# A change to a kernel

A Trainium2 kernel in raw Bass. Each change is traced through the code before it is run; then its result is given, and at the end why.

## The inputs

From the reference program:

~~~python
kernel_name = 'mk_adj_resnorm_d2_adj_r2_e33d61'
~~~

The reference program's inputs, by name, type and shape:

~~~text
x: float32 [1354, 256]
adj: int32 [1354, 1354]
L0_gnn_weight: float32 [256, 256]
L1_gnn_in_W: float32 [256, 256]
L1_gnn_in_b: float32 [256]
L1_gnn_out_W: float32 [256, 256]
L1_gnn_out_b: float32 [256]
L1_gnn_r_W: float32 [256, 768]
L1_gnn_r_b: float32 [256]
L1_gnn_z_W: float32 [256, 768]
L1_gnn_z_b: float32 [256]
L1_gnn_h_W: float32 [256, 768]
L1_gnn_h_b: float32 [256]
L1_gnn_o1_W: float32 [256, 256]
L1_gnn_o1_b: float32 [256]
L1_gnn_o2_W: float32 [256, 256]
L1_gnn_o2_b: float32 [256]
~~~

## The kernel

This version passes the check below. Parts that the changes do not touch are left out, as marked.

~~~python
from contextlib import ExitStack
import concourse.bass as bass
from concourse import mybir
ALU = mybir.AluOpType
ACT = mybir.ActivationFunctionType
AX_X = mybir.AxisListType.X
AX_XY = mybir.AxisListType.XY
F32 = mybir.dt.float32
F16 = mybir.dt.float16
I32 = mybir.dt.int32
P = 128
STEPS = 5
EPS = 1e-5
LO = 2048.0
# ... lines 15 to 17 left out
def gated_graph_net(nc: bass.Bass, x, adj, w0, in_W, in_b, out_W, out_b, r_W, r_b, z_W, z_b,
                    h_W, h_b, o1_W, o1_b, o2_W, o2_b, out):
    N, D = x.shape
    NC = -(-N // P)
    NF = N // P
    H = D // P
    TW = 512
    TILES = [(a, min(TW, N - a)) for a in range(0, N, TW)]
    NT = len(TILES)
    CPT = TW // P
    KC = 3 * H
    M6 = 3 * H
    G = M6 * P
    assert H == 2 and NT == 3 and r_W.shape == (D, 3 * D)
    def rows(c):
        return min(P, N - c * P)
    def chunks(t):
        return range(t * CPT, min((t + 1) * CPT, NC))
    def column_runs(t):
        c0, c1 = chunks(t)[0], chunks(t)[-1] + 1
        return [(P, c0, min(c1, NF))] + ([(rows(NF), NF, c1)] if c1 > NF else [])
    with ExitStack() as ctx:
        def sb(name, shape, dt=F32):
            return ctx.enter_context(nc.sbuf_tensor(name, shape, dt))
        def sem(name):
            return ctx.enter_context(nc.semaphore(name))
        A = sb("A", [P, NC, N], F16)
        AT = sb("AT", [P, NC, N], F16)
        X = sb("X", [P, NC, D])
        SnH = sb("SnH", [P, NC, D], F16)
        SnL = sb("SnL", [P, NC, D], F16)
        Sm = sb("Sm", [P, H, N])
        Wh = sb("Wh", [P, KC, G], F16)
        Wl = sb("Wl", [P, KC, G], F16)
        Wp = sb("Wp", [P, KC, G], F16)
        Oh = sb("Oh", [P, 2 * H, D], F16)
        Ol = sb("Ol", [P, 2 * H, D], F16)
        Op = sb("Op", [P, 2 * H, D], F16)
        ident = sb("ident", [P, P])
        ident16 = sb("ident16", [P, P], F16)
        b_gate = sb("b_gate", [P, M6])
        b_o1 = sb("b_o1", [P, H])
        b_o2 = sb("b_o2", [P, D])
        v_gate = sb("v_gate", [P, 2, M6])
        rdeg = sb("rdeg", [P, NC])
        cdeg = sb("cdeg", [P, NC])
        cdeg_parts = sb("cdeg_parts", [P, NC, NC])
        norm = sb("norm", [P, NC])
# ... lines 66 to 81 stand in the diff
        act_mem = sb("act_mem", [P, 4 * H * TW])
        gR, gZ, gH = (act_mem[:, q * H * TW:(q + 1) * H * TW].rearrange("p (k n) -> p k n", k=H)
                      for q in range(3))
        rs_mem = act_mem[:, 3 * H * TW:4 * H * TW].bitcast(F16).rearrange("p (s k n) -> p s k n", s=2, k=H)
        rsH, rsL = rs_mem[:, 0], rs_mem[:, 1]
        relu = act_mem[:, 0:NC * D].rearrange("p (c d) -> p c d", c=NC)
        XHL = act_mem[:, 0:NC * D].bitcast(F16).rearrange("p (s c d) -> p s c d", s=2, c=NC)
        gt_mem = sb("gt_mem", [P, 4 * G])
        gT = gt_mem[:, :].rearrange("p (k g) -> p k g", k=4)
        XB = gt_mem[:, 0:NC * D].rearrange("p (c d) -> p c d", c=NC)
        sf_mem = sb("sf_mem", [P, 2 * N])
# ... lines 93 to 100 stand in the diff
        io_W = act_mem[:, NC * D:NC * D + 4 * D].rearrange("p (w k m) -> p w k m", w=2, k=H)
        o_W = Dc[:, 0:4 * D].rearrange("p (w k m) -> p w k m", w=2, k=H)
        deg_rows = nc.dram_tensor("deg_rows", [2, N], F32).ap()
        ps = ctx.enter_context(nc.psum_tensor("ps", [P, 8, TW], F32))
        def ps16(b):
            return ps[:, b, :].bitcast(F16)
# ... lines 107 to 112 left out
        bias_in = sem("bias_in")
# ... lines 114 to 123 left out
        w_scale = sem("w_scale")
        v_sum = sem("v_sum")
        v_ready = sem("v_ready")
        x_hi = sem("x_hi")
        x_lo = sem("x_lo")
        at_psA = sem("at_psA")
        at_psB = sem("at_psB")
        at_sbA = sem("at_sbA")
        at_sbB = sem("at_sbB")
# ... lines 133 to 140 stand in the diff
        norm_ready = sem("norm_ready")
# ... lines 142 to 149 stand in the diff
        mv_ready = sem("mv_ready")
        clip_ready = sem("clip_ready")
        norm_root = sem("norm_root")
        std_ready = sem("std_ready")
        rstd_ready = sem("rstd_ready")
        x1_ready = sem("x1_ready")
        job_ps = sem("job_ps")
        w_hi = sem("w_hi")
        w_lo = sem("w_lo")
        w_p = sem("w_p")
        sm_ready = sem("sm_ready")
        deg_out = sem("deg_out")
        deg_in = sem("deg_in")
# ... lines 163 to 169 left out
        gate_pre = [sem(f"{g}_pre") for g in "rzh"]
# ... lines 171 to 175 left out
        s_hi = sem("s_hi")
        s_lo = sem("s_lo")
        tn_ps = sem("tn_ps")
        tn_hi = sem("tn_hi")
# ... lines 180 to 186 stand in the diff
        y2_ready = sem("y2_ready")
        st2_ready = sem("st2_ready")
        mv2_ready = sem("mv2_ready")
        std2_ready = sem("std2_ready")
        rstd2_ready = sem("rstd2_ready")
        out_ready = sem("out_ready")
# ... lines 193 to 200 stand in the diff
            g = [i for i, (a, b) in enumerate(XG) if a <= c < b][0]
            return g + 1 + (XG[g][1] > NF)
        def x_runs(g):
            a, b = XG[g]
            return [(P, a, min(b, NF))] + ([(rows(NF), NF, b)] if b > NF else [])
        def split_count(job):
            return 2 + [j for j in JOBS if j[0] != "state"].index(job) + 1
# ... lines 208 to 212 left out
        def _(sp):
            for g, (a, b) in enumerate(XG):
                full = min(b, NF)
                sp.dma_start(X[:, a:full, :], x[a * P:full * P, :].rearrange("(c p) d -> p c d", p=P)) \
                  .then_inc(x_in[g], 16)
                if full < b:
                    sp.dma_start(X[0:rows(full), full, :], x[full * P:N, :]).then_inc(x_in[g], 16)
# ... lines 220 to 236 left out
            sp.dma_start(Dr[:, :], deg_rows[0:1, :].to_broadcast([P, N])).then_inc(deg_in, 16)
            sp.wait_ge(job_ps, JOBS.index(("outw", 0)) + 1)
            sp.dma_start(Dc[:, :], deg_rows[1:2, :].to_broadcast([P, N])).then_inc(deg_in, 16)
            writes = 0
            for t in range(NT):
                a, b = chunks(t)[0], chunks(t)[-1] + 1
                full = min(b, NF)
                sp.wait_ge(out_ready, b)
# ... lines 245 to 247 left out
                if full < b:
                    sp.dma_start(out[full * P:N, :], XB[0:rows(full), full, :]).then_inc(out_written, 16)
# ... lines 250 to 252 left out
        def _(pool):
# ... lines 254 to 257 left out
            def load_rows(c):
                pool.dma_start(A[0:rows(c), c, :], adj[c * P:c * P + rows(c), :]).then_inc(adj_in[c], 16)
# ... lines 260 to 269 left out
            def lowered(n, w, hi):
                pool.wait_ge(w_hi, n)
                nc.gpsimd.tensor_scalar(w, hi, 1.0 / LO, None, ALU.mult).then_inc(w_p, 1)
# ... lines 273 to 282 left out
            pool.wait_ge(job_ps, len(JOBS))
            pool.wait_ge(bias_in, 16 * 7)
            for c in range(NC):
                r = rows(c)
                pool.wait_ge(x1_ready, c + 1)
# ... lines 288 to 290 left out
        def _(pe):
            mm = nc.tensor.matmul
            def adj_transposes(j):
                rj = rows(j)
                pe.wait_ge(adj_in[j], 16)
                if j >= 1:
# ... lines 297 to 300 left out
                    elif 4 <= kc < KC:
                        pe.wait_ge(w_lo, kc - 3)
# ... lines 303 to 344 left out
            for t in range(NT):
                row_products(NC - 1, [(0, t), (1, t)]).then_inc(sum_done, 1)
            pe.wait_ge(w0_in, 16)
            pe.wait_ge(at_sbA, NC)
# ... lines 349 to 361 stand in the diff
                             start=(k == 0), stop=(k == H - 1))
                ins.then_inc(l0_done, 1)
            pe.wait_ge(io_in, 16 * 4)
            pe.wait_ge(gate_T, 4)
            for j, (kind, k) in enumerate(JOBS):
                b = PAIRS[j % 4]
                if j < 4:
                    pe.wait_ge(relu_ready, L0_READ[j])
# ... lines 370 to 376 stand in the diff
                        for m in range(H):
                            ins = mm(ps[:, b + hf, 0:G // 2], io_W[:, w, m, kh * P:(kh + 1) * P],
                                     gT[:, w * H + m, hf * G // 2:(hf + 1) * G // 2],
                                     start=(m == 0), stop=(m == H - 1))
                elif kind == "outw":
                    for w in range(2):
                        for kk in range(H):
                            for m in range(H):
                                ins = nc.tensor.transpose(
                                    ps[:, b + w, kk * D + m * P:kk * D + (m + 1) * P],
                                    o_W[:, w, m, kk * P:(kk + 1) * P], ident[:, :])
                else:
                    for c in chunks(k):
                        r = rows(c)
                        pe.wait_ge(x1_ready, c + 1)
                        for hf in range(H):
# ... lines 393 to 400 stand in the diff
                    adjacency = AT if g < H else A
                    f = (g % H) * P
                    if drained is not None and g % H == 0:
                        pe.wait_ge(uv_hi, drained + g // H)
                        pe.wait_ge(uv_lo, drained + g // H)
                    for k in ks:
                        r = rows(k)
                        for part in (SnH, SnL):
                            ins = mm(ps[:, AGG + g, 0:n], part[0:r, k, f:f + P], adjacency[0:r, k, a:a + n],
                                     start=(first and k == ks[0] and part is SnH),
                                     stop=(last and k == ks[-1] and part is SnL))
                    if last and g % H == H - 1:
                        ins.then_inc(agg_done, 1)
            def gate_products(t, q, m, kcs, first, last):
                a, n = TILES[t]
                col = (q * H + m) * P
                for kc in kcs:
# ... lines 418 to 423 left out
                    for w, v in ((Wh, hi), (Wl, hi), (Wp, lo)):
                        ins = mm(ps[:, BANK[t][q] + m, 0:n], w[:, kc, col:col + P], v,
                                 start=(first and kc == kcs[0] and w is Wh),
                                 stop=(last and kc == kcs[-1] and w is Wp))
                return ins
            def state_transposes(t, hi_ready, lo_ready):
                for i, (part, ready) in enumerate(((SfH, hi_ready), (SfL, lo_ready))):
                    pe.wait_ge(*ready)
                    for c in chunks(t):
                        r = rows(c)
                        for hf in range(H):
                            at = (c % CPT) * D + hf * P
# ... lines 436 to 471 stand in the diff
                neighbours(2, range(NC), True, True, 6 * st + 3)
                pe.wait_ge(uv_hi, 6 * st + 5)
                pe.wait_ge(uv_lo, 6 * st + 5)
                state_transposes(0, (s_hi, NT * st + 4), (s_lo, NT * st + 4))
                gates(1, st)
                pe.wait_ge(tn_hi, 4 * st + 5)
# ... lines 478 to 484 stand in the diff
                a, n = TILES[t]
                for m in range(H):
                    for kk in range(H):
                        for w, v in ((Oh, SfH), (Ol, SfH), (Op, SfL)):
                            ins = mm(ps[:, O1_BANK[t] + m, 0:n], w[:, kk, m * P:(m + 1) * P],
                                     v[:, kk, a:a + n], start=(kk == 0 and w is Oh),
                                     stop=(kk == H - 1 and w is Op))
                ins.then_inc(o1_done, 1)
            def out2(t):
                pe.wait_ge(t_hi, t + 1)
                pe.wait_ge(t_lo, t + 1)
                for c in chunks(t):
# ... lines 497 to 505 stand in the diff
            out1(0)
            out1(1)
            pe.wait_ge(s_hi, NT * STEPS + 3)
            pe.wait_ge(s_lo, NT * STEPS + 3)
            out1(2)
            out2(0)
            pe.wait_ge(tanh_ready, 4)
# ... lines 513 to 515 left out
        def _(act):
            def copy(o, i, scale=1.0):
                return nc.scalar.activation(o, i, ACT.Copy, scale=scale)
            with nc.allow_non_contiguous_dma(reason="biases become columns, once"):
                for q, b in enumerate((r_b, z_b, h_b)):
                    act.dma_start(b_gate[:, q * H:(q + 1) * H], b.rearrange("(k p) -> p k", p=P)) \
                       .then_inc(bias_in, 16)
                act.dma_start(b_o1[:, :], o1_b.rearrange("(k p) -> p k", p=P)).then_inc(bias_in, 16)
            for i, b in enumerate((in_b, out_b)):
                act.dma_start(b_in[:, i, :], b.rearrange("(a d) -> a d", a=1).to_broadcast([P, D])) \
                   .then_inc(bias_in, 16)
            act.dma_start(b_o2[:, :], o2_b.rearrange("(a d) -> a d", a=1).to_broadcast([P, D])).then_inc(bias_in, 16)
            def x_high(g):
                for r, a, b in x_runs(g):
                    copy(XHL[0:r, 0, a:b, :], X[0:r, a:b, :], xscale[0:r, 0:1]).then_inc(x_hi, 1)
# ... lines 531 to 542 left out
            def gate_sixth(kc):
                act.wait_ge(gate_ps, kc + 1)
                both = ps[:, 6:8, 0:G // 2]
                if kc < 4:
                    copy(gT[:, kc, :].rearrange("p (a g) -> p a g", a=2), both).then_inc(gate_T, 1)
                else:
                    if kc == 4:
                        act.wait_ge(w_scale, 4)
                    copy(Wh[:, kc, :].rearrange("p (a g) -> p a g", a=2), both, wscale[:, 0:1]).then_inc(w_hi, 1)
# ... lines 552 to 558 left out
            for j in range(NC):
                if j >= AHEAD:
                    half_transposed(j)
# ... lines 562 to 573 stand in the diff
                    nc.scalar.activation(rstd[0:r, c0:c1], newton[0:r, 0, c0:c1], ACT.Sqrt).then_inc(done, 1)
            act.wait_ge(norm_ready, 1)
            for c in range(NC):
                r = rows(c)
# ... lines 578 to 605 stand in the diff
                    act.wait_ge(agg_done, 6 * st + 2 * t + s + 1)
                    copy(UVH[:, s * H:(s + 1) * H, a:a + n], ps[:, AGG + s * H:AGG + (s + 1) * H, 0:n], 1 / LO) \
                        .then_inc(uv_hi, 1)
            def gate(t, st, q, buf, func):
                a, n = TILES[t]
                for m in range(H):
                    act.wait_ge(gate_pre[q], 2 * NT * st + 2 * t + m + 1)
                    nc.scalar.activation(buf[:, m, 0:n], buf[:, m, 0:n], func, scale=wscale[:, 1:2],
                                         bias=b_gate[:, q * H + m:q * H + m + 1]).then_inc(gate_act[q], 1)
            def gates(t, st, before_h=None):
                a, n = TILES[t]
                gate(t, st, 0, gR, ACT.Sigmoid)
                act.wait_ge(rs_m, NT * st + t + 1)
                copy(rsH[:, :, 0:n], gR[:, :, 0:n], 1 / LO).then_inc(rs_hi, 1)
                gate(t, st, 1, gZ, ACT.Sigmoid)
                if before_h:
                    before_h()
                gate(t, st, 2, gH, ACT.Tanh)
                act.wait_ge(upd, 3 * NT * st + 3 * t + 3)
                copy(SfH[:, :, a:a + n], Sm[:, :, a:a + n], 1 / LO).then_inc(s_hi, 1)
            def state_nodes(t, count):
                act.wait_ge(tn_ps, count)
                c0, full = chunks(t)[0], min(chunks(t)[-1] + 1, NF)
                nf = full - c0
                copy(SnH[:, c0:full, :], ps16(TBANK[t])[:, 0:nf * D].rearrange("p (c d) -> p c d", c=nf), LO) \
                    .then_inc(tn_hi, 1)
                if full <= chunks(t)[-1]:
                    r = rows(full)
# ... lines 634 to 639 stand in the diff
                neighbours_hi(2, st)
                state_nodes(0, 6 * st + 3)
                gates(1, st)
                gates(2, st, lambda: state_nodes(1, 6 * st + 5))
            for t in range(NT):
                a, n = TILES[t]
                act.wait_ge(o1_done, t + 1)
# ... lines 647 to 656 stand in the diff
                return nc.vector.scalar_tensor_tensor(out=o, in0=hi, scalar=-LO, in1=full,
                                                      op0=ALU.mult, op1=ALU.add)
            dve.wait_ge(id_ready, 1)
            nc.vector.tensor_copy(ident16[:, :], ident[:, :]).then_inc(id16_ready, 1)
            def scales(out2, src, done):
                tmp = out2[:, 1:2]
                nc.vector.tensor_scalar(tmp.bitcast(I32), src.bitcast(I32), EXPONENT, None, ALU.bitwise_and) \
                    .then_inc(done, 1)
                dve.wait_ge(done, 1)
                nc.vector.tensor_scalar(tmp, tmp, LEAST, 1 / TOP, ALU.max, ALU.mult).then_inc(done, 1)
                dve.wait_ge(done, 2)
                nc.vector.reciprocal(out2[:, 0:1], tmp).then_inc(done, 2)
            nc.vector.memset(AT[:, NF, :], 0.0).then_inc(at_zero, 1)
            nc.vector.memset(peak[:, :], 0.0).then_inc(x_peak, 1)
            dve.wait_ge(x_peak, 1)
            for g, (c0, c1) in enumerate(XG):
                dve.wait_ge(x_in[g], 16 * (1 + (c1 > NF)))
                full = min(c1, NF)
# ... lines 675 to 680 left out
            def half_transposed(j):
# ... lines 682 to 684 left out
                nc.vector.tensor_copy(AT[:, 6:NF, j * P:j * P + rj], four[:, :, 0:rj]).then_inc(at_sbB, 1)
                if j == 0:
                    dve.wait_ge(at_zero, 1)
                nc.vector.tensor_copy(AT[0:rl, NF, j * P:j * P + rj],
                                      ps16(7)[0:rl, (NF - 6) * P:(NF - 6) * P + rj]).then_inc(at_sbB, 1)
# ... lines 690 to 694 left out
            def x_low(g):
                dve.wait_ge(x_hi, x_parts(XG[g][0]))
                for r, a, b in x_runs(g):
                    nc.vector.scalar_tensor_tensor(out=XHL[0:r, 1, a:b, :], in0=X[0:r, a:b, :],
                                                   scalar=xscale[0:r, 0:1], in1=XHL[0:r, 0, a:b, :],
                                                   op0=ALU.mult, op1=ALU.subtract).then_inc(x_lo, 1)
# ... lines 701 to 714 left out
            def other_peaks():
                dve.wait_ge(io_in, 16 * 4)
                for i, pair in enumerate((io_W, o_W)):
                    nc.vector.tensor_reduce(peak[:, 8 + i:9 + i], pair.rearrange("p w k m -> p (w k m)"), AX_X,
                                            ALU.max, apply_absolute_value=True).then_inc(w_peak, 1)
            def weight_scale():
# ... lines 721 to 723 left out
                nc.vector.scalar_tensor_tensor(out=peak_all[:, 8:9], in0=peak_all[:, 8:9], scalar=float(D),
                                               in1=peak_all[:, 5:6], op0=ALU.mult, op1=ALU.mult).then_inc(w_max, 1)
                dve.wait_ge(w_max, 2)
# ... lines 727 to 737 stand in the diff
                    nc.vector.tensor_tensor_reduce(junk[:, :], gates_raw[:, m, w * D:(w + 1) * D], b_in[:, w, :],
                                                   wscale[:, 0:1], 0.0, ALU.mult, ALU.add, v_gate[:, w, m:m + 1]) \
                        .then_inc(v_ready, 1)
# ... lines 741 to 744 left out
            for j in range(AHEAD, NC):
                half_transposed(j)
                if j - GATES_FROM in (4, 5):
                    kc = j - GATES_FROM
                    dve.wait_ge(w_hi, kc - 3)
                    nc.vector.scalar_tensor_tensor(
                        out=Wl[:, kc, :].rearrange("p (a g) -> p a g", a=2), in0=ps[:, 6:8, 0:G // 2],
                        scalar=wscale[:, 0:1], in1=Wh[:, kc, :].rearrange("p (a g) -> p a g", a=2),
                        op0=ALU.mult, op1=ALU.subtract).then_inc(w_lo, 1)
# ... lines 754 to 757 left out
            def exact_roots(y, v, r, c0, c1):
# ... lines 759 to 764 left out
                link(nc.vector.tensor_tensor(w, y, y, ALU.mult))
                link(nc.vector.scalar_tensor_tensor(out=w, in0=w, scalar=-0.5, in1=v, op0=ALU.mult, op1=ALU.mult))
                return nc.vector.scalar_tensor_tensor(out=y, in0=w, scalar=1.5, in1=y, op0=ALU.add, op1=ALU.mult)
            dve.wait_ge(cdeg_part, NC)
            nc.vector.tensor_reduce(cdeg[:, :], cdeg_parts[:, :, :], AX_X, ALU.add).then_inc(cdeg_ready, 1)
            dve.wait_ge(cdeg_ready, 1)
            nc.vector.tensor_scalar(newton[:, 0, :], cdeg[:, :], 1.0, None, ALU.max).then_inc(clip_ready, 1)
            dve.wait_ge(norm_root, 1)
# ... lines 773 to 786 stand in the diff
                for c in cs:
                    dve.wait_ge(s_stat, c + 1)
                    nc.vector.bn_aggr(mv[0:rows(c), c, :], stats[0:rows(c), c, :]).then_inc(s_mv, 1)
                for r, c0, c1 in column_runs(t):
                    dve.wait_ge(s_mv, c1)
                    nc.vector.tensor_scalar(newton[0:r, 0, c0:c1], mv[0:r, c0:c1, 1], EPS, None, ALU.add) \
                        .then_inc(s_var, 1)
# ... lines 794 to 811 stand in the diff
                    o, hi, full = (Ol[:, :, :].rearrange("p a d -> p (a d)"), Oh[:, :, :].rearrange("p a d -> p (a d)"),
# ... lines 813 to 837 stand in the diff
                    dve.wait_ge(uv_hi, 6 * st + 2 * t + s + 1)
                    low(UVL[:, s * H:(s + 1) * H, a:a + n], UVH[:, s * H:(s + 1) * H, a:a + n],
                        ps[:, AGG + s * H:AGG + (s + 1) * H, 0:n]).then_inc(uv_lo, 1)
            def gate(t, st, q, buf):
                a, n = TILES[t]
                dve.wait_ge(gate_done[q], NT * st + t + 1)
                for m in range(H):
                    nc.vector.scalar_tensor_tensor(
                        out=buf[:, m, 0:n], in0=Dr[:, a:a + n], scalar=v_gate[:, 0, q * H + m:q * H + m + 1],
                        in1=ps[:, BANK[t][q] + m, 0:n], op0=ALU.mult, op1=ALU.add).then_inc(gate_sum, 1)
                for m in range(H):
                    dve.wait_ge(gate_sum, 6 * NT * st + 6 * t + 2 * q + m + 1)
                    nc.vector.scalar_tensor_tensor(
                        out=buf[:, m, 0:n], in0=Dc[:, a:a + n], scalar=v_gate[:, 1, q * H + m:q * H + m + 1],
                        in1=buf[:, m, 0:n], op0=ALU.mult, op1=ALU.add).then_inc(gate_pre[q], 1)
            def gates(t, st, before_h=None):
                a, n = TILES[t]
                gate(t, st, 0, gR)
                dve.wait_ge(gate_act[0], 2 * NT * st + 2 * t + 2)
                nc.vector.tensor_tensor(gR[:, :, 0:n], gR[:, :, 0:n], Sm[:, :, a:a + n], ALU.mult) \
                    .then_inc(rs_m, 1)
                dve.wait_ge(rs_hi, NT * st + t + 1)
                low(rsL[:, :, 0:n], rsH[:, :, 0:n], gR[:, :, 0:n]).then_inc(rs_lo, 1)
                gate(t, st, 1, gZ)
                if before_h:
                    before_h()
                gate(t, st, 2, gH)
                dve.wait_ge(gate_act[2], 2 * NT * st + 2 * t + 2)
                nc.vector.scalar_tensor_tensor(out=gH[:, :, 0:n], in0=gH[:, :, 0:n], scalar=LO,
                                               in1=Sm[:, :, a:a + n], op0=ALU.mult,
                                               op1=ALU.subtract).then_inc(upd, 1)
                dve.wait_ge(gate_act[1], 2 * NT * st + 2 * t + 2)
                dve.wait_ge(upd, 3 * NT * st + 3 * t + 1)
                nc.vector.tensor_tensor(gH[:, :, 0:n], gH[:, :, 0:n], gZ[:, :, 0:n], ALU.mult).then_inc(upd, 1)
                dve.wait_ge(upd, 3 * NT * st + 3 * t + 2)
                nc.vector.tensor_tensor(Sm[:, :, a:a + n], Sm[:, :, a:a + n], gH[:, :, 0:n], ALU.add) \
                    .then_inc(upd, 1)
                dve.wait_ge(s_hi, NT * st + 3 + t + 1)
                low(SfL[:, :, a:a + n], SfH[:, :, a:a + n], Sm[:, :, a:a + n]).then_inc(s_lo, 1)
            def state_nodes(t, count):
                dve.wait_ge(tn_ps, count)
                c0, full = chunks(t)[0], min(chunks(t)[-1] + 1, NF)
                nf = full - c0
                b = ps16(TBANK[t] + 1)
                nc.vector.tensor_copy(SnL[:, c0:full, :], b[:, 0:nf * D].rearrange("p (c d) -> p c d", c=nf)) \
                    .then_inc(tn_lo, 1)
# ... lines 884 to 895 stand in the diff
                gates(1, st)
# ... lines 897 to 907 stand in the diff
                    bank, at = (2, 0, 4)[t] + (c % CPT) // 2, (c % 2) * D
# ... lines 909 to 919 stand in the diff
                last_norm(t)
_INS = ['x', 'adj', 'L0_gnn_weight', 'L1_gnn_in_W', 'L1_gnn_in_b', 'L1_gnn_out_W', 'L1_gnn_out_b',
        'L1_gnn_r_W', 'L1_gnn_r_b', 'L1_gnn_z_W', 'L1_gnn_z_b', 'L1_gnn_h_W', 'L1_gnn_h_b',
        'L1_gnn_o1_W', 'L1_gnn_o1_b', 'L1_gnn_o2_W', 'L1_gnn_o2_b']
def kernel(**inputs):
# ... lines 925 to 930 left out
    for name in _INS:
        a = _np.ascontiguousarray(inputs[name])
        arrays[f"in_{name}_dram"] = a
        args.append(nc.dram_tensor(f"in_{name}_dram", a.shape, _mybir.dt.from_np(a.dtype),
                                   kind="ExternalInput").ap())
# ... lines 936 to 940 left out
~~~

## The check

Each version is built for the chip and then run in the instruction-level simulator with its race detector on. The run must end, and the outputs must be finite and agree with the reference within bounds. A version can fail by a data race, a semaphore race, a deadlock, NaN or inf, wrong values, a read of memory that it has not written, or a refusal by the build. The simulator fills memory that was never written with NaN and refuses most reads of bytes that still belong to an earlier tile.

## Change 1, to the kernel above

~~~diff
--- before.py
+++ after.py
@@ -66,16 +66,18 @@
         stats = sb("stats", [P, NC, 6])
         mv = sb("mv", [P, NC, 2])
         rstd = sb("rstd", [P, NC])
+        shift = sb("shift", [P, NC])
         newton = sb("newton", [P, 2, NC])
         peak = sb("peak", [P, 10])
         peak_all = sb("peak_all", [P, 10])
         junk = sb("junk", [P, D])
         xscale = sb("xscale", [P, 2])
-        wscale = sb("wscale", [P, 2])
+        wscale = sb("wscale", [P, 3])
         uv = sb("uv", [P, 4 * N])
         UVH = uv[:, 0:2 * N].bitcast(F16).rearrange("p (k n) -> p k n", k=2 * H)
         UVL = uv[:, 2 * N:4 * N].bitcast(F16).rearrange("p (k n) -> p k n", k=2 * H)
         gates_raw = uv[:, 0:3 * H * 3 * D].rearrange("p (k m) -> p k m", k=3 * H)
+        b_in = uv[:, 9 * H * D:9 * H * D + 2 * D].rearrange("p (w d) -> p w d", w=2)
         Tm = uv[:, 0:2 * N].rearrange("p (k n) -> p k n", k=H)
         TH = uv[:, 2 * N:3 * N].bitcast(F16).rearrange("p (k n) -> p k n", k=H)
         TL = uv[:, 3 * N:4 * N].bitcast(F16).rearrange("p (k n) -> p k n", k=H)
@@ -93,8 +95,6 @@
         SfH = sf_mem[:, 0:N].bitcast(F16).rearrange("p (k n) -> p k n", k=H)
         SfL = sf_mem[:, N:2 * N].bitcast(F16).rearrange("p (k n) -> p k n", k=H)
         w0_sb = sf_mem[:, 0:2 * D].rearrange("p (k m) -> p k m", k=H)
-        b_in = SnL[:, :, :].rearrange("p c d -> p (c d)")[:, 0:4 * D].bitcast(F32) \
-            .rearrange("p (w d) -> p w d", w=2)
         Dr = sb("Dr", [P, N])
         Dc = sb("Dc", [P, N])
         row_copy = Dr[:, 0:N // 2].bitcast(F16)
@@ -133,8 +133,7 @@
         gate_ps = sem("gate_ps")
         gate_T = sem("gate_T")
         sum_done = sem("sum_done")
-        sum_act = sem("sum_act")
-        sum_dve = sem("sum_dve")
+        sum_read = sem("sum_read")
         l0_done = sem("l0_done")
         rdeg_ready = sem("rdeg_ready")
         cdeg_ready = sem("cdeg_ready")
@@ -142,8 +141,8 @@
         relu_ready = sem("relu_ready")
         res_ready = sem("res_ready")
         stat_ready = sem("stat_ready")
-        agg_ready = sem("agg_ready")
-        agg2_ready = sem("agg2_ready")
+        mv_part = sem("mv_part")
+        mv2_part = sem("mv2_part")
         norm_exact = sem("norm_exact")
         x_peak_part = sem("x_peak_part")
         w_max = sem("w_max")
@@ -180,7 +179,7 @@
         tn_lo = sem("tn_lo")
         o1_done = sem("o1_done")
         tanh_ready = sem("tanh_ready")
-        tm_ready = sem("tm_ready")
+        shift_ready = sem("shift_ready")
         t_hi = sem("t_hi")
         t_lo = sem("t_lo")
         o2_done = sem("o2_done")
@@ -193,8 +192,8 @@
         out_written = sem("out_written")
         AHEAD, GATES_FROM = 3, 4
         L0_BANK = [(6 + c) % 8 for c in range(NC)]
-        JOBS = [("outw", 0), ("fuse", 0), ("state", 0), ("fuse", 1), ("state", 1), ("fuse", 2),
-                ("state", 2), ("fuse", 3)]
+        JOBS = [("outw", 0), ("fuse", 0), ("fuse", 1), ("state", 0), ("fuse", 2), ("state", 1),
+                ("fuse", 3), ("state", 2)]
         PAIRS = [2, 4, 6, 0]
         L0_READ = [6, 8, 10, NC]
         def x_parts(c):
@@ -349,13 +348,11 @@
             pe.wait_ge(at_sbB, 2 * NC)
             for c in range(NC):
                 r = rows(c)
-                if c == 0:
-                    pe.wait_ge(sum_act, 1)
-                elif c == CPT:
-                    pe.wait_ge(sum_dve, 1)
-                elif c == 6:
-                    pe.wait_ge(sum_act, 2)
-                elif c >= 8:
+                if c % CPT == 0:
+                    pe.wait_ge(sum_read, c // CPT + 1)
+                if c == 4 + 2:
+                    pe.wait_ge(sum_read, 3)
+                if c >= 8:
                     pe.wait_ge(relu_ready, c - 7)
                 for k in range(H):
                     ins = mm(ps[0:r, L0_BANK[c], 0:D], Sm[:, k, c * P:c * P + r], w0_sb[:, k, :],
@@ -370,7 +367,7 @@
                 elif JOBS[j - 4][0] != "state":
                     pe.wait_ge(w_lo, split_count(JOBS[j - 4]))
                 else:
-                    pe.wait_ge(sm_ready, JOBS[j - 4][1] + 1)
+                    pe.wait_ge(s_hi, JOBS[j - 4][1] + 1)
                 if kind == "fuse":
                     w, kh = divmod(k, H)
                     for hf in range(2):
@@ -393,8 +390,8 @@
                             ins = nc.tensor.transpose(ps[:, b + hf, (c % CPT) * P:(c % CPT) * P + r],
                                                       X[0:r, c, hf * P:(hf + 1) * P], ident[0:r, 0:r])
                 ins.then_inc(job_ps, 1)
-            pe.wait_ge(w_lo, split_count(JOBS[-1]))
-            pe.wait_ge(sm_ready, NT)
+            pe.wait_ge(s_hi, 2)
+            pe.wait_ge(w_lo, split_count(("fuse", 3)))
             def neighbours(t, ks, first, last, drained=None):
                 a, n = TILES[t]
                 for g in range(2 * H):
@@ -436,36 +433,40 @@
                             ins = nc.tensor.transpose(ps16(TBANK[t] + i)[0:r, at:at + P],
                                                       part[:, hf, c * P:c * P + r], ident16[:, :])
                     ins.then_inc(tn_ps, 1)
-            def gates(t, st, between=None):
+            def gates(t, st):
                 for q in range(2):
                     for m in range(H):
                         ins = gate_products(t, q, m, range(KC), True, True)
                     ins.then_inc(gate_done[q], 1)
-                if between:
-                    between()
                 if t < 2:
                     pe.wait_ge(gate_pre[0], 2 * NT * st + 2 * t + 2)
                 else:
                     pe.wait_ge(gate_pre[1], 2 * NT * st + 2 * t)
                 for m in range(H):
                     gate_products(t, 2, m, range(2 * H), True, False)
+                if t == 2:
+                    state_transposes(1, (s_hi, NT * st + 5), (s_lo, NT * st + 5))
+                    pe.wait_ge(gate_pre[1], 2 * NT * st + 2 * t + 2)
                 pe.wait_ge(rs_hi, NT * st + t + 1)
                 pe.wait_ge(rs_lo, NT * st + t + 1)
                 for m in range(H):
                     ins = gate_products(t, 2, m, range(2 * H, KC), False, True)
                 ins.then_inc(gate_done[2], 1)
             with pe.Fori(0, STEPS) as st:
+                pe.wait_ge(tn_hi, 4 * st + 1)
+                pe.wait_ge(tn_lo, 4 * st + 1)
+                neighbours(0, range(0, CPT), True, False)
                 pe.wait_ge(tn_hi, 4 * st + 2)
                 pe.wait_ge(tn_lo, 4 * st + 2)
-                neighbours(0, range(0, 2 * CPT - 2), True, False)
+                neighbours(0, range(CPT, 2 * CPT - 2), False, False)
                 state_transposes(2, (s_hi, NT * st + 3), (s_lo, NT * st + 3))
                 neighbours(0, range(2 * CPT - 2, 2 * CPT), False, False)
                 pe.wait_ge(tn_hi, 4 * st + 4)
                 pe.wait_ge(tn_lo, 4 * st + 4)
                 neighbours(0, range(2 * CPT, NC), False, True)
                 neighbours(1, range(NC), True, True, 6 * st + 1)
-                pe.wait_ge(w_p, split_count(JOBS[-1]))
-                pe.wait_ge(w_lo, split_count(JOBS[-1]))
+                pe.wait_ge(w_p, split_count(("fuse", 3)))
+                pe.wait_ge(w_lo, split_count(("fuse", 3)))
                 pe.wait_ge(uv_hi, 6 * st + 2)
                 pe.wait_ge(uv_lo, 6 * st + 2)
                 gates(0, st)
@@ -478,7 +479,7 @@
                 pe.wait_ge(tn_lo, 4 * st + 5)
                 pe.wait_ge(uv_hi, 6 * st + 6)
                 pe.wait_ge(uv_lo, 6 * st + 6)
-                gates(2, st, lambda: state_transposes(1, (s_hi, NT * st + 5), (s_lo, NT * st + 5)))
+                gates(2, st)
             O1_BANK = (0, 4, 6)
             O2_BANK = (2, 0, 4)
             def out1(t):
@@ -497,9 +498,9 @@
                     r = rows(c)
                     bank, at = O2_BANK[t] + (c % CPT) // 2, (c % 2) * D
                     for kk in range(H):
-                        for v, w in ((TH, Oh), (TH, Ol), (TL, Op)):
+                        for v, w in ((TH, Oh), (TH, Ol), (TL, Oh)):
                             ins = mm(ps[0:r, bank, at:at + D], v[:, kk, c * P:c * P + r], w[:, H + kk, :],
-                                     start=(kk == 0 and w is Oh), stop=(kk == H - 1 and w is Op))
+                                     start=(kk == 0 and w is Oh and v is TH), stop=(kk == H - 1 and v is TL))
                     ins.then_inc(o2_done, 1)
             pe.wait_ge(tn_hi, 4 * STEPS + 2)
             pe.wait_ge(tn_lo, 4 * STEPS + 2)
@@ -562,12 +563,12 @@
                 if 0 <= j - GATES_FROM < KC:
                     gate_sixth(j - GATES_FROM)
                 row_sums(j)
+            for t in range(NT):
+                a, n = TILES[t]
+                act.wait_ge(sum_done, t + 1)
+                copy(Sm[:, :, a:a + n], ps[:, 2 * t:2 * t + 2, 0:n]).then_inc(sum_read, 1)
             act.wait_ge(clip_ready, 1)
             nc.scalar.activation(norm[:, :], newton[:, 0, :], ACT.Sqrt).then_inc(norm_root, 1)
-            for t in (0, 2):
-                a, n = TILES[t]
-                act.wait_ge(sum_done, t + 1)
-                copy(Sm[:, :, a:a + n], ps[:, 2 * t:2 * t + 2, 0:n]).then_inc(sum_act, 1)
             def roots(t, mv_done, done):
                 for r, c0, c1 in column_runs(t):
                     act.wait_ge(mv_done, t + 1 + (c1 > NF))
@@ -578,28 +579,40 @@
                 act.wait_ge(l0_done, c + 1)
                 nc.scalar.activation(relu[0:r, c, :], ps[0:r, L0_BANK[c], 0:D],
                                      ACT.Relu, scale=norm[0:r, c:c + 1]).then_inc(relu_ready, 1)
-                if c == 2 * CPT - 1:
-                    roots(0, mv_ready, std_ready)
-            for j, (kind, k) in enumerate(JOBS):
+            def weights_high(kind, k):
+                j = JOBS.index((kind, k))
                 b = PAIRS[j % 4]
-                if kind == "state":
-                    a, n = TILES[k]
-                    if k < 2:
-                        roots(k + 1, mv_ready, std_ready)
-                        cs = chunks(k)
-                        act.wait_ge(x1_ready, cs[-1] + 1)
-                        copy(SnH[:, cs[0]:cs[-1] + 1, :], X[:, cs[0]:cs[-1] + 1, :], LO).then_inc(tn_hi, 1)
-                    act.wait_ge(job_ps, j + 1)
-                    copy(SfH[:, :, a:a + n], ps[:, b:b + 2, 0:n]).then_inc(s_hi, 1)
-                    copy(Sm[:, :, a:a + n], ps[:, b:b + 2, 0:n], LO).then_inc(sm_ready, 1)
-                elif kind == "fuse":
-                    act.wait_ge(job_ps, j + 1)
-                    copy(Wh[:, k, :].rearrange("p (a g) -> p a g", a=2), ps[:, b:b + 2, 0:G // 2],
-                         wscale[:, 0:1]).then_inc(w_hi, 1)
+                act.wait_ge(job_ps, j + 1)
+                if kind == "fuse":
+                    o, full = Wh[:, k, :].rearrange("p (a g) -> p a g", a=2), ps[:, b:b + 2, 0:G // 2]
                 else:
-                    act.wait_ge(job_ps, j + 1)
-                    copy(Oh[:, :, :].rearrange("p a d -> p (a d)"),
-                         ps[:, b:b + 2, :].rearrange("p a n -> p (a n)"), wscale[:, 0:1]).then_inc(w_hi, 1)
+                    o, full = (Oh[:, :, :].rearrange("p a d -> p (a d)"),
+                               ps[:, b:b + 2, :].rearrange("p a n -> p (a n)"))
+                copy(o, full, wscale[:, 0:1]).then_inc(w_hi, 1)
+            def first_nodes(t):
+                cs = chunks(t)
+                act.wait_ge(x1_ready, cs[-1] + 1)
+                copy(SnH[:, cs[0]:cs[-1] + 1, :], X[:, cs[0]:cs[-1] + 1, :], LO).then_inc(tn_hi, 1)
+            def first_features(t):
+                j = JOBS.index(("state", t))
+                b = PAIRS[j % 4]
+                a, n = TILES[t]
+                act.wait_ge(job_ps, j + 1)
+                copy(Sm[:, :, a:a + n], ps[:, b:b + 2, 0:n], LO).then_inc(sm_ready, 1)
+                copy(SfH[:, :, a:a + n], ps[:, b:b + 2, 0:n]).then_inc(s_hi, 1)
+            weights_high("outw", 0)
+            roots(0, mv_ready, std_ready)
+            weights_high("fuse", 0)
+            first_nodes(0)
+            weights_high("fuse", 1)
+            first_features(0)
+            roots(1, mv_ready, std_ready)
+            weights_high("fuse", 2)
+            first_nodes(1)
+            first_features(1)
+            roots(2, mv_ready, std_ready)
+            weights_high("fuse", 3)
+            first_features(2)
             def neighbours_hi(t, st):
                 a, n = TILES[t]
                 for s in range(2):
@@ -634,6 +647,7 @@
                     copy(SnH[0:r, full, :], ps16(TBANK[t])[0:r, nf * D:(nf + 1) * D], LO).then_inc(tn_hi, 1)
             with act.Fori(0, STEPS) as st:
                 state_nodes(2, 6 * st + 1)
+                act.wait_ge(v_ready, 2 * M6)
                 neighbours_hi(0, st)
                 neighbours_hi(1, st)
                 gates(0, st)
@@ -647,10 +661,15 @@
                 for m in range(H):
                     nc.scalar.activation(Tm[:, m, a:a + n], ps[:, (0, 4, 6)[t] + m, 0:n], ACT.Tanh,
                                          scale=wscale[:, 1:2], bias=b_o1[:, m:m + 1]).then_inc(tanh_ready, 1)
-                act.wait_ge(tm_ready, t + 1)
-                copy(TH[:, :, a:a + n], Tm[:, :, a:a + n], 1 / LO).then_inc(t_hi, 1)
+                act.wait_ge(tanh_ready, 2 * t + 2)
+                copy(TH[:, :, a:a + n], Tm[:, :, a:a + n], LO).then_inc(t_hi, 1)
             for t in range(NT):
                 roots(t, mv2_ready, std2_ready)
+                for c in chunks(t):
+                    r = rows(c)
+                    act.wait_ge(shift_ready, t + 1 + (c >= NF))
+                    nc.scalar.activation(XB[0:r, c, :], XB[0:r, c, :], ACT.Identity, scale=rstd[0:r, c:c + 1],
+                                         bias=shift[0:r, c:c + 1]).then_inc(out_ready, 1)
         @block.vector
         def _(dve):
             def low(o, hi, full):
@@ -727,11 +746,11 @@
                 nc.vector.tensor_reduce(peak_all[:, 4:5], peak_all[:, 5:10], AX_X, ALU.max).then_inc(w_max, 1)
                 dve.wait_ge(w_max, 3)
                 scales(wscale, peak_all[:, 4:5], w_scale)
-            def bias_vectors(i):
-                if i == 0:
-                    dve.wait_ge(bias_in, 16 * 7)
-                    dve.wait_ge(w_scale, 4)
-                for n in range(4 * i, 4 * i + 4):
+                nc.vector.tensor_scalar(wscale[:, 2:3], wscale[:, 1:2], 1.0 / LO, None, ALU.mult).then_inc(w_scale, 1)
+            def bias_vectors():
+                dve.wait_ge(bias_in, 16 * 7)
+                dve.wait_ge(w_scale, 5)
+                for n in range(2 * M6):
                     w, m = divmod(n, M6)
                     if n:
                         dve.wait_ge(v_ready, n)
@@ -773,14 +792,8 @@
             exact_roots(norm, newton, P, 0, NC).then_inc(norm_exact, 1)
             dve.wait_ge(norm_exact, 1)
             nc.vector.tensor_scalar(norm[:, :], norm[:, :], xscale[:, 1:2], None, ALU.mult).then_inc(norm_ready, 1)
-            bias_vectors(0)
-            dve.wait_ge(sum_done, 2)
-            a, n = TILES[1]
-            nc.vector.tensor_copy(Sm[:, :, a:a + n], ps[:, 2:4, 0:n]).then_inc(sum_dve, 1)
-            bias_vectors(1)
-            bias_vectors(2)
-            def layer_norm(t, src, dst, sems):
-                s_stat, s_mv, s_var, s_std, s_rstd, s_out = sems
+            def moments(t, src, sems):
+                s_stat, s_mv, s_var, s_std, s_rstd = sems
                 cs = chunks(t)
                 for c in cs:
                     nc.vector.bn_stats(stats[0:rows(c), c, :], src[0:rows(c), c, :]).then_inc(s_stat, 1)
@@ -794,18 +807,18 @@
                 for r, c0, c1 in column_runs(t):
                     dve.wait_ge(s_std, t + 1 + (c1 > NF))
                     exact_roots(rstd, newton, r, c0, c1).then_inc(s_rstd, 1)
-                for c in cs:
-                    r = rows(c)
-                    dve.wait_ge(s_rstd, t + 1 + (c >= NF))
-                    nc.vector.tensor_scalar(dst[0:r, c, :], src[0:r, c, :], mv[0:r, c, 0:1], rstd[0:r, c:c + 1],
-                                            ALU.subtract, ALU.mult).then_inc(s_out, 1)
             def first_norm(t):
                 dve.wait_ge(res_ready, chunks(t)[-1] + 1)
-                layer_norm(t, X, X, (stat_ready, agg_ready, mv_ready, std_ready, rstd_ready, x1_ready))
-            def fused_low(j, k):
-                b = PAIRS[j % 4]
-                dve.wait_ge(w_hi, split_count(JOBS[j]))
-                if JOBS[j][0] == "fuse":
+                moments(t, X, (stat_ready, mv_part, mv_ready, std_ready, rstd_ready))
+                for c in chunks(t):
+                    r = rows(c)
+                    dve.wait_ge(rstd_ready, t + 1 + (c >= NF))
+                    nc.vector.tensor_scalar(X[0:r, c, :], X[0:r, c, :], mv[0:r, c, 0:1], rstd[0:r, c:c + 1],
+                                            ALU.subtract, ALU.mult).then_inc(x1_ready, 1)
+            def weights_low(kind, k):
+                b = PAIRS[JOBS.index((kind, k)) % 4]
+                dve.wait_ge(w_hi, split_count((kind, k)))
+                if kind == "fuse":
                     o, hi, full = (Wl[:, k, :].rearrange("p (a g) -> p a g", a=2),
                                    Wh[:, k, :].rearrange("p (a g) -> p a g", a=2), ps[:, b:b + 2, 0:G // 2])
                 else:
@@ -813,25 +826,30 @@
                                    ps[:, b:b + 2, :].rearrange("p a n -> p (a n)"))
                 nc.vector.scalar_tensor_tensor(out=o, in0=full, scalar=wscale[:, 0:1], in1=hi,
                                                op0=ALU.mult, op1=ALU.subtract).then_inc(w_lo, 1)
-            def first_state(t):
-                a, n = TILES[t]
-                if t < 2:
-                    dve.wait_ge(tn_hi, t + 1)
-                    c0, c1 = chunks(t)[0], chunks(t)[-1] + 1
-                    nc.vector.scalar_tensor_tensor(
-                        out=SnL[:, c0:c1, :], in0=X[:, c0:c1, :], scalar=LO, in1=SnH[:, c0:c1, :],
-                        op0=ALU.mult, op1=ALU.subtract).then_inc(tn_lo, 1)
-                dve.wait_ge(sm_ready, t + 1)
+            def first_nodes(t):
+                dve.wait_ge(tn_hi, t + 1)
+                c0, c1 = chunks(t)[0], chunks(t)[-1] + 1
+                nc.vector.scalar_tensor_tensor(
+                    out=SnL[:, c0:c1, :], in0=X[:, c0:c1, :], scalar=LO, in1=SnH[:, c0:c1, :],
+                    op0=ALU.mult, op1=ALU.subtract).then_inc(tn_lo, 1)
+            def first_features(t):
+                a, n = TILES[t]
                 dve.wait_ge(s_hi, t + 1)
                 low(SfL[:, :, a:a + n], SfH[:, :, a:a + n], Sm[:, :, a:a + n]).then_inc(s_lo, 1)
             first_norm(0)
-            for j, (kind, k) in enumerate(JOBS):
-                if kind == "state":
-                    if k < 2:
-                        first_norm(k + 1)
-                    first_state(k)
-                else:
-                    fused_low(j, k)
+            weights_low("outw", 0)
+            weights_low("fuse", 0)
+            first_nodes(0)
+            weights_low("fuse", 1)
+            first_norm(1)
+            first_features(0)
+            first_nodes(1)
+            weights_low("fuse", 2)
+            first_norm(2)
+            first_features(1)
+            weights_low("fuse", 3)
+            first_features(2)
+            bias_vectors()
             def neighbours_lo(t, st):
                 a, n = TILES[t]
                 for s in range(2):
@@ -884,12 +902,12 @@
                 if full <= chunks(t)[-1]:
                     r = rows(full)
                     nc.vector.tensor_copy(SnL[0:r, full, :], b[0:r, nf * D:(nf + 1) * D]).then_inc(tn_lo, 1)
-            dve.wait_ge(deg_in, 32)
-            dve.wait_ge(v_ready, 2 * M6)
             with dve.Fori(0, STEPS) as st:
                 state_nodes(2, 6 * st + 2)
                 neighbours_lo(0, st)
                 neighbours_lo(1, st)
+                dve.wait_ge(deg_in, 32)
+                dve.wait_ge(v_ready, 2 * M6)
                 gates(0, st)
                 neighbours_lo(2, st)
                 state_nodes(0, 6 * st + 4)
@@ -897,11 +915,10 @@
                 gates(2, st, lambda: state_nodes(1, 6 * st + 6))
             def split_tanh(t):
                 a, n = TILES[t]
-                dve.wait_ge(tanh_ready, 2 * t + 2)
-                nc.vector.tensor_scalar(Tm[:, :, a:a + n], Tm[:, :, a:a + n], LO, None, ALU.mult) \
-                    .then_inc(tm_ready, 1)
                 dve.wait_ge(t_hi, t + 1)
-                low(TL[:, :, a:a + n], TH[:, :, a:a + n], Tm[:, :, a:a + n]).then_inc(t_lo, 1)
+                nc.vector.scalar_tensor_tensor(out=TL[:, :, a:a + n], in0=Tm[:, :, a:a + n], scalar=LO,
+                                               in1=TH[:, :, a:a + n], op0=ALU.mult, op1=ALU.subtract) \
+                    .then_inc(t_lo, 1)
             def last_norm(t):
                 for c in chunks(t):
                     r = rows(c)
@@ -909,11 +926,16 @@
                     dve.wait_ge(o2_done, min(c // 2 * 2 + 2, NC))
                     dve.wait_ge(xb_ready, c + 1)
                     nc.vector.scalar_tensor_tensor(out=XB[0:r, c, :], in0=ps[0:r, bank, at:at + D],
-                                                   scalar=wscale[0:r, 1:2],
+                                                   scalar=wscale[0:r, 2:3],
                                                    in1=XB[0:r, c, :], op0=ALU.mult, op1=ALU.add) \
                         .then_inc(y2_ready, 1)
                 dve.wait_ge(y2_ready, chunks(t)[-1] + 1)
-                layer_norm(t, XB, XB, (st2_ready, agg2_ready, mv2_ready, std2_ready, rstd2_ready, out_ready))
+                moments(t, XB, (st2_ready, mv2_part, mv2_ready, std2_ready, rstd2_ready))
+                for r, c0, c1 in column_runs(t):
+                    dve.wait_ge(rstd2_ready, t + 1 + (c1 > NF))
+                    nc.vector.scalar_tensor_tensor(out=shift[0:r, c0:c1], in0=mv[0:r, c0:c1, 0], scalar=-1.0,
+                                                   in1=rstd[0:r, c0:c1], op0=ALU.mult, op1=ALU.mult) \
+                        .then_inc(shift_ready, 1)
             for t in range(NT):
                 split_tanh(t)
             for t in range(NT):
~~~

### Trace

1. Hunks in order.
 - `shift` [P,NC] is added, `wscale` grows to 3 columns, and `b_in` moves from `SnL` into `uv` at 9·H·D.
 - Semaphores are swapped: `sum_read`, `mv_part`, `mv2_part`, `shift_ready`.
 - `JOBS` is reordered.
 - PE: L0 waits use `sum_read`, a state pair is freed by `s_hi`, and the waits after the jobs change.
 - PE: `gates(2)` moves its transposes and adds a `gate_pre[1]` wait. `neighbours(0)` is split at `tn 4*st+1`. `out2` uses TL·Oh.
 - ACT: all three sum copies, a straight-line job order, a `v_ready` wait, an LO-scaled TH, and Identity for the last norm.
 - DVE: `wscale[:,2:3]`, a late `bias_vectors`, a split `layer_norm`, later `deg_in`/`v_ready` waits, and `shift`.

2. `b_in` bounds. H=2 and D=256 (D = H·P), so the start is 4608 and the end 5120 words. `gates_raw` is 6·768 = 4608 words and ends where `b_in` starts. `L0_READ` ends `10, NC` and the banks 2,3,10 fall in pair 0-1, so NC=11 and NF=10. With a partial last chunk N>1280 and 4N>5120. It fits, with no overlap.

3. Who overwrites `b_in` or `gates_raw` before `bias_vectors` reads them? UVH is first written in `neighbours_hi(0)`, which now stands behind `act.wait_ge(v_ready, 2 * M6)` = 12. UVL is written by DVE only after `uv_hi`, hence after that wait. The 12 increments come from DVE before its loop, and ACT's preceding `state_nodes(2, 1)` needs only PE's transposes, which wait `s_hi`/`s_lo` 3, raised earlier on ACT and DVE. No cycle, and the late reads are protected. DVE's own `v_ready` and `deg_in` waits still precede `gates(0)`.

4. L0 waits: c=0 needs `sum_read` 1, c=4 needs 2, c=6 and c=8 need 3. Banks are (6+c)%8: c=2,3 overwrite 0-1 (tile 0), c=4,5 overwrite 2-3 (tile 1), c=6,7 overwrite 4-5 (tile 2). The Sm columns used by c=4..7 are tile 1, by c=8..10 tile 2. ACT is the only writer of `sum_read`, in tile order. Both Sm data and banks are covered.

5. Job order. Splits are outw 3, fuse0 4, fuse1 5, fuse2 6, fuse3 7. Pairs 2,4,6,0 repeat. Job 4 (fuse2) waits `w_lo` 3, job 5 (state1) 4, job 6 (fuse3) 5, job 7 (state2) `s_hi` 1. Each matches the pair's former owner. For state0, ACT now writes Sm first and SfH second, so `s_hi` marks the second of two ACT reads; the Trainium skill calls ScalarE's queue strict FIFO, and the Sm copy precedes. DVE's `low`, which dropped its `sm_ready` wait, rests on the same order.

6. Does the new three-engine order lock?
 - ACT: outw high needs job 0 (relu 6, already issued by ACT). `roots(0)` needs DVE `first_norm(0)` moments, which need only `res_ready`. Then fuse0, `first_nodes(0)` (x1 4), fuse1, state0 (job 3: relu 11, x1 4).
 - DVE: after `first_norm(0)` come outw low, fuse0 low, nodes 0, fuse1 low. Each partner precedes on ACT. `first_norm(1)` needs `roots(1)`, which follows state0 on ACT, whose needs are met.
 - Middle: fuse2 (job 4, `w_lo` 3), nodes 1 (x1 8), state1 (job 5, `w_lo` 4, x1 8), then `roots(2)`. DVE `first_norm(2)` waits there after fuse2 low.
 - End: fuse3 (job 6, `w_lo` 5), state2 (job 7, x1 11).
 The order drains.

7. Step-loop counts. `tn_hi` starts at 2, then per step +2 (tile 2's two runs), +1, +1. At st=1 the values 5 and 6 are tiles 0 and 1, so `4*st+1` and `4*st+2` name exactly chunks 0-3 and 4-7. Those are the SnH/SnL chunks each `neighbours(0, ...)` part reads.

8. Starting `neighbours(0)` at `4*st+1` drops the earlier guard that tile 1's node copies, and so tile 2's r and z reads by DVE, had finished. Can its start=True matmuls hit undrained banks? The values of AGG, BANK and TBANK are left out. The replacement is visible: in `gates(2)`, `pe.wait_ge(gate_pre[1], 2 * NT * st + 2 * t + 2)`, st=0 gives 6, counted after DVE has read both z banks, and r before them in order. The waits suggest r/z of tile 2 in AGG's four banks: `gates(2)` stands behind `uv` 6, its h behind tile 1's z, its transposes behind `s_lo` 5. Under that reading h and TBANK[1] lie outside AGG. Nothing printed shows an overlap.

9. Does that added wait deadlock? DVE raises `gate_pre[1]` to 6 from `gate_done[1]` of tile 2, already issued by PE, before DVE's `state_nodes(1)`. The transposes need `s_hi`/`s_lo` 5, from `gates(1)`. h's finish comes after both. No cycle in the first, middle or last step.

10. Entry to the loop: PE waits `s_hi` 2 and `w_lo` 7. State1 held 4-5, fuse3 6-7, while state2's 0-1 is guarded by `state_transposes(2)` waiting `s_hi` 3. If AGG is banks 4-7, this is exactly enough.

11. `wscale[:,2:3]` reads column 1 after `dve.wait_ge(done, 2)` made it visible. The count ends at 5; a wait for 4 needs the reciprocal's +2, since 2+1=3. `bias_vectors` waits 5, so the later DVE read in `last_norm` is ordered.

12. Values in the output layer. TH = fp16(2048·T), at most 2048; TL is the remainder. Sum TH·Oh + TH·Ol + TL·Oh carries LO, and `wscale` column 2 divides by LO. The start flag holds only for kk=0, (TH,Oh), stop only for the last TL. ACT waits its own `tanh_ready` 2t+2 before reading Tm, and DVE reads Tm behind `t_hi`. The algebra agrees.

13. Last norm. shift = -mean·rstd; ACT computes rstd·XB+shift, with Identity taking [r,1] scale and bias. `shift_ready` goes 1, 2, 3, 4 and the waits are `t + 1 + (c >= NF)`: chunks 8, 9 need 3, chunk 10 needs 4. DVE's `bn_stats` reads of XB precede shift. `roots(t+1)` on ACT follows tile t's Identity, which needs nothing later. SP's `out_ready` still reaches 11.

14. First-norm buffers: SfH tile 0 lies over `w0_sb`, but ACT has waited `l0_done` 11 by then. XB over gT is guarded by `job_ps` 8. SBUF growth is about 48 bytes.

15. Forecast: the riskiest access is `neighbours(0)` into AGG before tile 1's copies finish, closed by the `gate_pre[1]` wait as far as the printed lines show. The remaining doubt is the unprinted bank tables. No fault is established, so a pass is expected.

Verdict before the run: it passes the check (chance of passing: 85 in 100).

### Result

The version passed the check.

## Why change 1 passed

A near version failed with a data race:

~~~text
PsumBankConflict: PSUM bank conflict (core 0): Activation READ(ps) and the earlier PE WRITE(ps) both use PSUM bank 6, partitions 0-31, and nothing orders them: the earlier instruction is PE instruction #307 and engine Activation is only synchronized with PE instructions through #291.
Prior Instruction I-552 :  PE Matmult out=[dt.float32@ps_set+3072:[[4096, 128], [1, 256]]] in=[dt.float32@sf_mem_set+256:[[2708, 128], [1, 256]], dt.float32@Sm_set+2378:[[2708, 128], [1, 128]]] start_tensor_calc=False stop_tensor_calc=True tile_size=(128, 128) tile_position=(0, 0)  update:S[l0_done]++1
[cut]
~~~

From that version to this one:

~~~diff
--- before.py
+++ after.py
@@ -351,7 +351,7 @@
                 if c % CPT == 0:
                     pe.wait_ge(sum_read, c // CPT + 1)
-                elif c == 4 + 2:
+                if c == 4 + 2:
                     pe.wait_ge(sum_read, 3)
-                elif c >= 8:
+                if c >= 8:
                     pe.wait_ge(relu_ready, c - 7)
                 for k in range(H):
~~~

The weakest place is the L0 loop at c=8. There `if c % CPT == 0:` and `if c >= 8:` both hold, so PE waits for `sum_read` 3 and also `pe.wait_ge(relu_ready, c - 7)`, that is 1. The matmul writes bank `L0_BANK[8]` = (6+8)%8 = 6, which chunk 0 also used. Only the relu wait shows that ACT has read chunk 0 out of it.

In the near version `elif c >= 8:` was skipped at c=8 because `c % CPT == 0` had already matched. Chunks 9 and 10 kept their waits.

The message fits exactly. `ps_set+3072` is bank 6 at 512 floats a bank. `Sm_set+2378`, with 1354 floats per k, is k=1 at column 1024, so chunk 8. PE #307 stands 16 instructions after #291, or eight chunks of two matmuls, so ACT was synchronized only through chunk 0; its read is very likely chunk 0's relu.

The kernel before the change tested c == 0, CPT, 6 and >= 8, which never coincide, so its `elif` was safe.

The rule, from the Trainium skill's PSUM page and the message: accesses by two engines to one bank and quadrant must be ordered.

On a chip. No chip run of this version is shown, and a pass in the simulator leaves that open.

The trace in hindsight. No step's conclusion is false, but step 2 words its ground wrongly: 2, 3 and 10 are chunks, not banks, and `L0_READ` alone would also fit NC=12. Step 4 is the place that decides the case, and it is incomplete: it lists "c=6 and c=8 need 3" and concludes "Both Sm data and banks are covered", but follows only the `sum_read` waits. The reuse of banks 6, 7 and 0 by chunks 8, 9 and 10, and `relu_ready` 1, 2 and 3, are never traced. Step 15 names `neighbours(0)` as the riskiest access, which is not where the near version broke.

Steps 8 and 10 rest on the left-out AGG, BANK and TBANK values. The pass settles for the simulator that no conflict arises there. The message's 2708 floats give N=1354, confirming the 11 chunks inferred in step 2.

To carry over. When waits in a loop sit in an if/elif chain and a condition is widened, evaluate every branch at each index where two conditions hold, and check that a PSUM bank reused there still waits for its last reader.
